# A change to a kernel

A Trainium2 kernel in raw Bass. Each change is traced through the code before it is run; then its result is given, and at the end why.

## The inputs

From the reference program:

~~~python
kernel_name = 'mk_decoder_preln_d1_seqx_r8_2435d9'
~~~

The reference program's inputs, by name, type and shape:

~~~text
x: float32 [1, 1024, 128]
ctx_1024: float32 [1, 6404, 128]
mask_BxSxS2_ik0: int32 [1, 1024, 6404]
L0_attn_W_q: float32 [128, 128]
L0_attn_W_k: float32 [128, 128]
L0_attn_W_v: float32 [128, 128]
L0_attn_W_o: float32 [128, 128]
L0_attn_W_down_kv: float32 [128, 32]
L0_attn_W_up_k: float32 [32, 128]
L0_attn_W_up_v: float32 [32, 128]
L0_xattn_W: float32 [128, 128]
L0_xattn_b: float32 [128]
L0_ffn_w_gate: float32 [352, 128]
L0_ffn_w_up: float32 [352, 128]
L0_ffn_w_down: float32 [128, 352]
~~~

## The kernel

This version passes the check below. Parts that the changes do not touch are left out, as marked.

~~~python
from contextlib import ExitStack
import numpy as np
import concourse.bass as bass
from concourse import mybir
ALU = mybir.AluOpType
ACT = mybir.ActivationFunctionType
AX = mybir.AxisListType
F32 = mybir.dt.float32
BF16 = mybir.dt.bfloat16
I32 = mybir.dt.int32
F32R = mybir.dt.float32r
P = 128
BANK = 512
HEADS = 16
LAMBDA_DECAY = 0.01
NEG = -1000000.0
LN_EPS = 1e-5
BLOCK = 16
PARTS = 3
SLOTS = 2 * PARTS - 1
CLEAR_ROW = 64
ONES_PAIR = 1.0 + 127.0 * 2.0 ** -16
MATH_ROWS = 112
SHIFT_ROW = 112
FULL_ROWS = SHIFT_ROW + PARTS
HG = 4
VW = 32
def decoder_layer(nc, x, ctx, mask, w_q, w_k, w_v, w_o, w_down_kv, w_up_k, w_up_v,
                  xw, xb, w_gate, w_up, w_down, out):
    S, D = x.shape[1], x.shape[2]
    S2 = ctx.shape[1]
    DL = w_down_kv.shape[1]
    FF = w_gate.shape[0]
    HD = D // HEADS
    NT = S // P
    NG = HEADS // HG
    NH = S // BANK
    TPB = BANK // P
    NK = -(-S2 // P)
    NKF = S2 // P
    KREM = S2 - NKF * P
    NC = -(-S2 // BANK)
    MP = 2 * BANK
    NMP = -(-S2 // MP)
    NF = -(-FF // P)
    SCALE = float(D) ** -0.5
    MID_TOKEN = S // 2
    ROUNDER = 1.5 * 2.0 ** 22
    TIE_DOWN = 1.0 - 2.0 ** -22
    NKW = FF // P
    assert FF > NKW * P
    assert D == P and HD == 8 and KREM > 0
    UNITS = HG * TPB
    BLKS = NH * NT
    PAIRS = NG * BLKS // 2
    PU = 2 * HG + 1
    MAX_LEAD = 7
    MEM_FRONT = 19
    SCALE_UNITS = (28, 36, 44)
    QUANT_PAIR = 3
    MEM_UNIT = 8
    MEM_LAG = 2
    EARLY_PAIR = PAIRS - 4
    EARLY_J = 4
    EARLY_MASKS = 6
    WARM_UP = 28
    KEEP_WARM = 4
    TAIL_NORM = 40
    TAIL_HIDDEN = 46
    LEAD = 7
    with ExitStack() as stack:
        def sb(name, shape, dt=F32):
            return stack.enter_context(nc.sbuf_tensor(name, shape, dt))
        def sem(name):
            return stack.enter_context(nc.semaphore(name))
        PS = stack.enter_context(nc.psum_tensor("banks", [P, 8, BANK], F32))
        k_scratch = nc.dram_tensor("key_parts", [2, SLOTS, HD, HEADS, S], BF16, kind="Internal").ap()
        q_scratch = nc.dram_tensor("query_parts", [2, NH, PARTS, HD, HEADS, BANK], BF16, kind="Internal").ap()
        ident = sb("ident", [P, P])
        wq_sb = sb("wq_sb", [P, D]); wo_sb = sb("wo_sb", [P, D])
        xw_sb = sb("xw_sb", [P, D]); xwT = sb("xwT", [P, D]); xb_sb = sb("xb_sb", [P, 1])
# ... lines 82 to 89 left out
        row_max = sb("row_max", [P, NG * NH * UNITS])
# ... lines 91 to 95 left out
        EXP_W = 2 * BANK
        NE = -(-S2 // EXP_W)
        esum = sb("esum", [P, NT, NE]); rden = sb("rden", [P, NT])
        with ExitStack() as first_stack:
            def sb0(name, shape, dt=F32):
                return first_stack.enter_context(nc.sbuf_tensor(name, shape, dt))
# ... lines 102 to 112 left out
        NB = 2
        with ExitStack() as self_stack:
            def sb1(name, shape, dt=F32):
                return self_stack.enter_context(nc.sbuf_tensor(name, shape, dt))
# ... lines 117 to 121 left out
        OPB = 4 * HG * S // 2
# ... lines 123 to 128 left out
        NRING = 4
        mring = sb("mring", [P, NRING, MP], I32)
        mask_0 = sb("mask_0", [P, 3, BANK], I32)
        MEM_CUTS = (0, 13, 26, 39, NK)
        EM = NC + EARLY_MASKS
        assert NRING * MP == NT * HEADS * VW
        def operand(buf, which):
            return ops[buf][:, which, :, :]
        QL, KL, QU, KU = range(4)
        SPLIT_ORDER = (KL, QL, QU, KU)
        turn_of = SPLIT_ORDER.index
        def queries(buf, which, half):
            return ops[buf][:, which, :, :].rearrange("p h n -> p (h n)").rearrange(
                "p (a h n) -> p a h n", a=NH, h=HG)[:, half, :, :]
        def early_mask_room(n):
            i, w = n % EARLY_MASKS, chunk(n % NC)[1]
            return mask_0[:, i, 0:w] if i < 3 else pT[:, i - 3, 0:w].bitcast(I32)
        def mask_piece_of(n):
            return (n // NC - 1) * NMP + n % NC // 2 - EARLY_MASKS // 2
        def early_slot(n, j):
            return (n - EARLY_PAIR) * PU + j - EARLY_J
        EARLY_SLOTS = (PAIRS - EARLY_PAIR) * PU - EARLY_J
        def early_rows(s):
            return {0: 0, 1: 1, 4: 2, 9: 3}.get(s)
        def early_step(s):
            return {2: (0, 1), 3: (0, 2), 5: (0, 4), 7: (0, 5), 8: (0, 6), 10: (0, 7),
                    11: (1, 1), 13: (1, 2), 15: (1, 4), 18: (1, 5), 20: (1, 6), 22: (1, 7)}.get(s)
        def early_logits(s):
            c = -(-12 * (s - 12) // 19)
            return c if s >= 12 and c < NC and 12 + 19 * c // 12 == s else None
        def early_mask(n, j):
            return {(28, 4): 0, (28, 6): 1, (28, 8): 2, (29, 0): 3, (29, 2): 4, (29, 4): 5,
                    (30, 4): 6, (30, 6): 7, (30, 8): 8, (31, 0): 9, (31, 2): 10, (31, 4): 11, (31, 6): 12}.get((n, j))
        def row_bank(t):
            return 7 if t < 4 or t % 2 == 1 else 5
        def logits_sb(t):
            return (logits_0, logits_1)[t % 2]
        def ffn_weights():
            both = wg_raw[:, :, :].rearrange("p (a n) d -> p a (n d)", a=2)
            return ((both[:, 0, :], NF * D // BLOCK), (both[:, 1, :], NF * D // BLOCK), (wd_raw[:, :], FF // BLOCK))
        def weight_room(i):
            nb = ffn_weights()[i][1]
            small = turnT[:, :, :].rearrange("p a n -> p (a n)").rearrange("p (w a n) -> p w a n", w=4, a=2)
            return [small[:, i, 0, 0:nb], small[:, i, 1, 0:nb]] + [
                a[:, 0:nb * BLOCK] for a in (wguT[:, :, :].rearrange("p a n -> p (a n)"),
                                             wdT[:, :, :].rearrange("p j n -> p (j n)"),
                                             hT[:, :, :].rearrange("p j n -> p (j n)"))]
# ... lines 176 to 179 left out
        assert MEM_FRONT + NG * NH * BANK // D == NK
        def first_mem(k, rows):
            return mem_front[0:rows, k, :] if k < MEM_FRONT else mem_back[0:rows, k - MEM_FRONT, :]
        def spare_rows(b, w):
            return ops[b][CLEAR_ROW:P, w, :, :].rearrange("p h n -> p (h n)").bitcast(F32)
        flat = lambda a: a.rearrange("p a b -> p (a b)")
        e_minus, e_plus = flat(probs[:, 0:2, :]), flat(probs[:, 2:4, :])
        scaled = [probs[:, 4, :], probs[:, 5, :]]
# ... lines 188 to 199 left out
        s_mid = sem("mid_ready"); s_lo = sem("lo_ready"); s_scr = [sem(f"scratch_written_{w}") for w in range(4)]
        s_op = [[sem(f"lower_operands_loaded_{b}") for b in range(NB)], [sem(f"upper_operands_loaded_{b}") for b in range(NB)]]
        s_scr0 = sem("first_half_written"); s_op0 = sem("first_half_operands_loaded"); s_mt = sem("memT_psum_ready"); s_mtc = sem("memT_psum_taken")
        s_vclear = sem("v_ext_cleared")
        dch = sem("vector_chain")
        s_mx = sem("max_scores_ready"); s_mxd = sem("max_scores_taken")
        s_mT = sem("maxT_ready"); s_sp = sem("shift_split"); s_sh = [sem("shift_loaded_0"), sem("shift_loaded_1")]
        s_st = sem("scoresT_ready"); s_p = sem("probs_ready"); s_sel = sem("diag_selected")
        s_pv = sem("pv_block_done"); s_pu = sem("pv_diag_done"); s_ot = sem("oT_taken")
        s_o1 = sem("o_rows_ready"); s_o2 = sem("attn_rows_ready"); s_o3 = sem("attnT_psum"); s_o4 = sem("attnT_ready")
        s_o5 = sem("wo_ready"); s_o6 = sem("x2_var_ready"); s_o7 = sem("x2_rstd_ready"); s_o8 = sem("x2n_ready")
# ... lines 211 to 223 left out
        block = stack.enter_context(nc.Block())
        def unit(b, i):
            half, pair, odd = b // NT, b % NT // 2, b % 2
            head = i // 2 + 2 * ((i + odd) % 2)
            on = i % 2 == 0
            return head, (half if on else 1 - half) * TPB + pair, half
        def max_slot(mu):
            return (mu + max(mu - 1, 0) // UNITS) % 2
        def rows_slot(hg):
            return (hg + 1) % 2
        NMASK = (NT - 1) * NMP - EARLY_MASKS // 2
        def mask_tile(n):
            return (n + EARLY_MASKS // 2) // NMP + 1
        def attn_turn(t, c):
            first = NC - LEAD + 1
            return (t + 3, c - first) if c >= first else (t + 2, c + NC - first)
        def chunk(c):
            return c * BANK, min(BANK, S2 - c * BANK)
        def tiles_of(c):
            return [(k, min(P, S2 - k * P)) for k in range(c * TPB, min((c + 1) * TPB, NK))]
        def logits_bank(n):
            return 4 + n % 2 if n < NC else n % 2
        def down_bank(t):
            return 6 if t == NT - 1 else 7
        def up_bank(t):
            return 6 if t == NT - 1 else 7
        def store(sp, t):
            sp.wait_ge(s_f12, t + 1)
            sp.dma_start(out[0, t * P:(t + 1) * P, :], x_sb[:, t, :]).then_inc(s_out, 16)
        @block.sync
        def _(sp):
            sp.dma_start(x_sb[:, :, :], x[0].rearrange("(t p) d -> p t d", p=P)).then_inc(s_x, 16)
            for dst, src in ((wq_sb, w_q), (xw_sb, xw), (wo_sb, w_o)):
                sp.dma_start(dst[:, :], src).then_inc(s_w, 16)
            sp.dma_start(xb_sb[:, :], xb.rearrange("(p a) -> p a", a=1)).then_inc(s_w, 16)
            def store_parts(w):
                if w in (KL, KU):
                    for part, ready in ((0, s_hi), (1, s_mid), (2, s_lo)):
                        sp.wait_ge(ready, NH * (turn_of(w) + 1))
                        for slot in range(part, SLOTS, PARTS):
                            sp.dma_start(k_scratch[w // 2, slot].rearrange("d h n -> (d h) n"),
                                         parts_sb[:, w, part, :]).then_inc(s_scr[w], 16)
                    return
                for half in range(NH):
                    sp.wait_ge(s_lo, NH * turn_of(w) + half + 1)
                    sp.dma_start(q_scratch[w // 2, half].rearrange("a d h n -> (d h) a n"),
                                 parts_sb[:, w, :, half * BANK:(half + 1) * BANK]).then_inc(
                                     s_scr0 if w == QL and half == 0 else s_scr[w], 16)
            def load_operand(g, w):
                if g == 0:
                    sp.wait_ge(s_scr[w], 16 * (SLOTS if w in (KL, KU) else 1 if w == QL else NH))
                if g < NB:
                    sp.wait_ge(s_spare[g], 2 + 2 * g)
                if g == 0 and w in (QL, QU):
                    sp.wait_ge(s_qz, 2)
                for s in range(PARTS):
                    rows = operand(g % NB, w)[s * PARTS * HD:(s + 1) * PARTS * HD, :, :]
                    if w in (KL, KU):
                        src = k_scratch[w // 2, s:s + PARTS, :, g * HG:(g + 1) * HG].rearrange("a d h n -> (a d) h n")
                    else:
                        rows = rows.rearrange("p h n -> p (h n)").rearrange("p (a m) -> p a m", a=NH)
                        src = q_scratch[w // 2, :, :, :, g * HG:(g + 1) * HG].rearrange("f a d h n -> (a d) f (h n)")
                    sp.dma_start(rows, src).then_inc(s_op0 if g == 0 and w == KL else s_op[w // 2][g % NB], 16)
            def load_first_queries(half):
                sp.wait_ge(s_spare[0], 2)
                sp.wait_ge(s_qz, 2)
                if half == 0:
                    sp.wait_ge(s_scr0, 16)
                else:
                    sp.wait_ge(s_scr[QL], 16)
                for s in range(PARTS):
                    rows = queries(0, QL, half)[s * PARTS * HD:(s + 1) * PARTS * HD, :, :]
                    sp.dma_start(rows.rearrange("p h n -> p (h n)"),
                                 q_scratch[0, half, :, :, 0:HG].rearrange("a d h n -> (a d) (h n)")).then_inc(
                                     s_op0 if half == 0 else s_op[0][0], 16)
            def load_mem(i):
                k0, k1 = MEM_CUTS[i], min(MEM_CUTS[i + 1], NKF)
                sp.dma_start(mem[:, k0:k1, :], ctx[0, k0 * P:k1 * P].rearrange("(t p) d -> p t d", p=P)).then_inc(s_mem[i], 16)
                if k1 < MEM_CUTS[i + 1]:
                    sp.dma_start(mem[0:KREM, NKF, :], ctx[0, NKF * P:S2]).then_inc(s_mem[i], 16)
            def load_early_mask(n):
                t, c = n // NC, n % NC
                k0, kw = chunk(c)
                if n >= EARLY_MASKS:
                    sp.wait_ge(s_mu, n - EARLY_MASKS + 1)
                sp.dma_start(early_mask_room(n), mask[0, t * P:(t + 1) * P, k0:k0 + kw]).then_inc(s_me[n % EARLY_MASKS], 16)
            def load_mask(n):
                t, m = (n + EARLY_MASKS // 2) // NMP + 1, (n + EARLY_MASKS // 2) % NMP
                w = min(MP, S2 - m * MP)
                if n >= NRING:
                    sp.wait_ge(s_mu, EM + n - NRING + 1)
                sp.dma_start(mring[:, n % NRING, 0:w],
                             mask[0, t * P:(t + 1) * P, m * MP:m * MP + w]).then_inc(s_mk[n % NRING], 16)
            def load_shift(hg):
                g, half = hg // NH, hg % NH
                sp.wait_ge(s_sp, hg + 1)
                for w in (QL, QU):
                    for i in range(PARTS):
                        row = queries(g % NB, w, half)[SHIFT_ROW + i:SHIFT_ROW + i + 1, :, :]
                        sp.dma_start(row.rearrange("p h (t q) -> p (h t) q", q=P),
                                     shift_parts[:, i, :]).then_inc(s_sh[hg % 2], 16)
            sp.dma_start(mem_front[:, :, :], ctx[0, 0:MEM_FRONT * P].rearrange("(t p) d -> p t d", p=P)).then_inc(s_mf, 16)
            sp.dma_start(mem_back[:, 0:NKF - MEM_FRONT, :],
# ... lines 327 to 376 left out
            def link(ins):
                chain[0] += 1
                ins.then_inc(s_pool, 1)
                pool.wait_ge(s_pool, chain[0])
# ... lines 381 to 433 left out
            def rstd_of(t, ready, done):
                pool.wait_ge(ready, t + 1)
                pool.tensor_tensor(rstd[:, t:t + 1], mv[:, t, 1:2], half_neg[:, t:t + 1], ALU.pow).then_inc(done, 1)
                pool.wait_ge(done, t + 1)
            def early_mask_piece(n):
                pool.wait_ge(s_me[n % EARLY_MASKS], 16 * (n // EARLY_MASKS + 1))
                src = early_mask_room(n)
                pool.tensor_scalar(src.bitcast(F32), src, -1.0, -NEG, ALU.add, ALU.mult).then_inc(s_ma, 1)
                pool.wait_ge(s_ma, n + 1)
            def mask_piece(n):
                w = min(MP, S2 - (n + EARLY_MASKS // 2) % NMP * MP)
                pool.wait_ge(s_mk[n % NRING], 16 * (n // NRING + 1))
                src = mring[:, n % NRING, 0:w]
                pool.tensor_scalar(src.bitcast(F32), src, -1.0, -NEG, ALU.add, ALU.mult).then_inc(s_ma, 1)
                pool.wait_ge(s_ma, EM + n + 1)
# ... lines 449 to 486 left out
        def _(act):
# ... lines 488 to 509 left out
            def high_and_middle(w):
                for half in range(NH):
                    cols = slice(half * BANK, (half + 1) * BANK)
                    act.wait_ge(s_scaled, NH * turn_of(w) + half + 1)
                    act.activation(parts_sb[:, w, 0, cols], scaled[half], ACT.Copy).then_inc(s_hi, 1)
                for half in range(NH):
                    cols = slice(half * BANK, (half + 1) * BANK)
                    act.wait_ge(s_rem, NH * turn_of(w) + half + 1)
                    act.activation(parts_sb[:, w, 1, cols], scaled[half], ACT.Copy).then_inc(s_mid, 1)
            high_and_middle(KL)
            high_and_middle(QL)
# ... lines 521 to 532 left out
            def mem_high(c):
                k0, kw = chunk(c)
                act.wait_ge(s_mt, c + 1)
                if c == 0:
                    act.wait_ge(s_scr0, 16)
                    for w in range(4):
                        act.wait_ge(s_scr[w], 16 * (SLOTS if w in (KL, KU) else 1 if w == QL else NH))
                act.activation(memT_hi[:, k0:k0 + kw], PS[:, c % 4, 0:kw], ACT.Copy).then_inc(s_mhi, 1)
            def mem_low(c):
                k0, kw = chunk(c)
                act.wait_ge(s_mls, c + 1)
                act.activation(memT_lo[:, k0:k0 + kw], PS[:, c % 4, 0:kw], ACT.Copy).then_inc(s_mlo, 1)
# ... lines 545 to 549 left out
            def take_oT(half):
                act.wait_ge(s_pu, NT // 2 * (half + 1))
                act.activation(oT[:, half, :], PS[:, 3, :], ACT.Copy).then_inc(s_ot, 1)
# ... lines 553 to 584 left out
            def exp_piece(t, e):
                act.wait_ge(s_nm, t + 1)
                w = min(EXP_W, S2 - e * EXP_W)
                y = logits_sb(t)[:, e * EXP_W:e * EXP_W + w]
                act.activation(y, y, ACT.Exp, bias=neg_max[:, t:t + 1],
                               accum_out=esum[:, t, e:e + 1]).then_inc(s_e, 1)
            def take_pT(t, c):
                n = t * NC + c
                act.wait_ge(s_pt, n + 1)
                if n >= 3:
                    act.wait_ge(s_ov, n - 2)
                full = [k for k, kw in tiles_of(c) if kw == P]
                o = len(full) * P
                last = act.activation(pT[:, n % 3, 0:o], PS[:, 2 + n % 2, 0:o], ACT.Copy)
                if len(full) < len(tiles_of(c)):
                    last = act.activation(pT[0:KREM, n % 3, o:o + P], PS[0:KREM, 2 + n % 2, o:o + P], ACT.Copy)
                last.then_inc(s_pc, 1)
            def ffn_weight(n):
                act.wait_ge(s_fwt, n + 1)
                if n < 2 * NF:
                    i, j = n // NF, n % NF
                    w = min(P, FF - j * P)
                    act.activation(wguT[:, i, j * P:j * P + w], PS[:, 7, 0:w], ACT.Copy).then_inc(s_fwc, 1)
                else:
                    for j in range(NF):
                        w = min(P, FF - j * P)
                        last = act.activation(wdT[0:w, j, :], PS[0:w, 7, j * P:(j + 1) * P], ACT.Copy)
                    last.then_inc(s_fwc, 1)
# ... lines 613 to 646 left out
        def _(dve):
            chain = [0]
            def link(ins):
                chain[0] += 1
                ins.then_inc(dch, 1)
                dve.wait_ge(dch, chain[0])
            def moments(t, src):
                link(dve.bn_stats(stats[:, t, :], src))
                link(dve.bn_aggr(mv[:, t, :], stats[:, t, :]))
# ... lines 656 to 673 left out
            def scale_operand(w, half):
                b, scale = (2, SCALE) if w in (QL, QU) else (0, 1.0)
                e = e_minus if w in (QL, KU) else e_plus
                dve.wait_ge(s_kq, half + 1 + (NH if w in (QL, QU) else 0))
                if turn_of(w) > 0:
                    dve.wait_ge(s_lo, NH * turn_of(w) + half - 1)
                dve.scalar_tensor_tensor(scaled[half], PS[:, b + half, :], scale, e[:, half * BANK:(half + 1) * BANK],
                                         ALU.mult, ALU.mult).then_inc(s_scaled, 1)
            dve.wait_ge(s_tab, 2)
            for w in SPLIT_ORDER:
# ... lines 684 to 688 left out
                for half in range(NH):
                    cols = slice(half * BANK, (half + 1) * BANK)
                    dve.wait_ge(s_hi, NH * turn_of(w) + half + 1)
                    dve.tensor_tensor(scaled[half], scaled[half], parts_sb[:, w, 0, cols], ALU.subtract).then_inc(s_rem, 1)
                for half in range(NH):
                    cols = slice(half * BANK, (half + 1) * BANK)
                    dve.wait_ge(s_mid, NH * turn_of(w) + half + 1)
                    dve.tensor_tensor(parts_sb[:, w, 2, cols], scaled[half], parts_sb[:, w, 1, cols], ALU.subtract).then_inc(s_lo, 1)
            def max_unit(mu):
                qt = (mu // UNITS) % NH * TPB + mu % TPB
                dve.wait_ge(s_mx, mu + 1)
                off = S - P - qt * P
                rows = PS[:, 4 + 2 * max_slot(mu):6 + 2 * max_slot(mu), :].rearrange("p a b -> p (a b)")
                dve.tensor_tensor_reduce(out=rows, in0=rows,
                                         in1=decay[:, off:off + S], scale=1.0, scalar=-3.0e38,
                                         op0=ALU.mult, op1=ALU.max,
                                         accum_out=row_max[:, mu:mu + 1]).then_inc(s_mxd, 1)
            def weight_scales(i):
                x, nb = ffn_weights()[i]
                sc, inv = weight_room(i)[0:2]
                dve.wait_ge(s_fw, 80)
                link(dve.tensor_reduce(sc, x.rearrange("p (b k) -> p b k", k=BLOCK), axis=AX.X, op=ALU.max,
                                       apply_absolute_value=True))
                link(dve.tensor_scalar(sc, sc, 1.0 / 6.0, 1e-12, ALU.mult, ALU.max))
                link(dve.reciprocal(inv, sc))
                dve.tensor_scalar(inv, inv, TIE_DOWN, None, ALU.mult).then_inc(s_fsc, 1)
            def shift_split(g):
                dve.wait_ge(s_mT, g + 1)
                src = PS[0:UNITS, 4 + 2 * rows_slot(g), 0:P]
                if g >= 1:
                    dve.wait_ge(s_sh[(g - 1) % 2], 16 * 2 * PARTS * ((g - 1) // 2 + 1))
                link(dve.tensor_scalar(shift_parts[:, 0, :], src, -1.0, None, ALU.mult))
                link(dve.scalar_tensor_tensor(shift_r[:, 0, :], src, -1.0, shift_parts[:, 0, :], ALU.mult, ALU.subtract))
                link(dve.tensor_copy(shift_parts[:, 1, :], shift_r[:, 0, :]))
                dve.tensor_tensor(shift_parts[:, 2, :], shift_r[:, 0, :], shift_parts[:, 1, :], ALU.subtract).then_inc(s_sp, 1)
            dve.wait_ge(s_tab, 3)
            def attn_rows(t):
                dve.wait_ge(s_o1, t + 1)
                rows = PS[:, row_bank(t), :].rearrange("p (h v) -> p h v", v=VW)
                link(dve.reciprocal(head_rcp[:, :], rows[:, :, HD]))
                dve.tensor_tensor(xn[:, t, :].rearrange("p (h d) -> p h d", d=HD), rows[:, :, 0:HD],
                                  head_rcp[:, :].unsqueeze(2).broadcast_to([P, HEADS, HD]), ALU.mult).then_inc(s_o2, 1)
                dve.wait_ge(s_o2, t + 1)
# ... lines 732 to 745 left out
            def max_turn(mu):
                if mu >= UNITS and mu % UNITS == 1 and mu < NG * NH * UNITS + UNITS:
                    shift_split(mu // UNITS - 1)
                if mu < NG * NH * UNITS:
                    max_unit(mu)
# ... lines 751 to 778 left out
            def finish_tile(t):
                dve.wait_ge(s_e, NE * (t + 1))
                link(dve.tensor_reduce(rden[:, t:t + 1], esum[:, t, :], axis=AX.X, op=ALU.add))
                link(dve.reciprocal(rden[:, t:t + 1], rden[:, t:t + 1]))
                dve.wait_ge(s_ov, NC * (t + 1))
                dve.scalar_tensor_tensor(x_sb[:, t, :], PS[:, 4 + t % 2, 0:D], rden[:, t:t + 1], x_sb[:, t, :],
                                         ALU.mult, ALU.add).then_inc(s_x3, 1)
                dve.wait_ge(s_x3, t + 1)
# ... lines 787 to 857 left out
        def _(pe):
            def mm(o, a, b, start=True, stop=True, alone=False):
                return pe.matmul(o, a, b, start=start, stop=stop, skip_group_check=alone)
            pe.wait_ge(s_ident, 1)
            def keep_warm(n, bank=3):
                for _ in range(n):
                    pe.transpose(PS[:, bank, 0:P], ident[:, :], ident[:, :])
# ... lines 865 to 874 left out
            pe.wait_ge(s_wc, 2)
            mm(PS[:, 6, 0:2 * D], wkvT, w_lift).then_inc(s_wp, 1)
            keep_warm(KEEP_WARM)
            for t in range(NT):
                if t % TPB == 0:
                    pe.wait_ge(s_xn, t // TPB + 1)
                last = pe.transpose(PS[:, 4 + t // TPB, (t % TPB) * P:(t % TPB + 1) * P], xn[:, t, :], ident[:, :])
                if t % TPB == TPB - 1:
# ... lines 883 to 885 left out
            for i in range(NH):
                pe.wait_ge(s_xTc, i + 1)
                mm(PS[:, i, :], w_rec[:, 0:D], cols(xT, i)).then_inc(s_kq, 1)
            for i in range(NH):
                mm(PS[:, 2 + i, :], wq_dh, cols(xT, i)).then_inc(s_kq, 1)
            for t in range(NT):
                last = mm(PS[:, 6 + t // TPB, (t % TPB) * P:(t % TPB + 1) * P], xT[:, t * P:(t + 1) * P], w_rec[:, D:2 * D])
            last.then_inc(s_v, 1)
            pe.transpose(PS[:, 4, 0:P], xw_sb[:, :], ident[:, :]).then_inc(s_xwp, 1)
            def max_unit(mu):
                hg, h = mu // UNITS, mu % UNITS // TPB
                g, qt = hg // NH, hg % NH * TPB + mu % TPB
                if hg >= 1 and mu % UNITS == 1:
                    pe.wait_ge(s_mxd, mu)
                elif hg >= 1 and mu % UNITS == 2:
                    pe.wait_ge(s_sp, hg)
                elif mu >= 2:
                    pe.wait_ge(s_mxd, mu - 1)
                if mu % UNITS == 0 and hg % NH == 0:
                    if hg == 0:
                        pe.wait_ge(s_op0, 16 * 2 * PARTS)
                    else:
                        pe.wait_ge(s_op[0][g % NB], 16 * 2 * PARTS * (g // NB + 1) - (16 * PARTS if g % NB == 0 else 0))
                    pe.wait_ge(s_spare[g % NB], 2 + 2 * (g % NB))
                if mu == UNITS:
                    pe.wait_ge(s_op[0][0], 16 * PARTS)
                ql, kl = queries(g % NB, QL, hg % NH), operand(g % NB, KL)
                j = mu % TPB
                for i in range(NH):
                    last = mm(PS[:, 4 + 2 * max_slot(mu) + i, :], ql[0:MATH_ROWS, h, j * P:(j + 1) * P],
                              kl[0:MATH_ROWS, h, i * BANK:(i + 1) * BANK])
                last.then_inc(s_mx, 1)
            def max_rows(g):
                pe.wait_ge(s_mxd, UNITS * (g + 1))
                pe.transpose(PS[0:UNITS, 4 + 2 * rows_slot(g), 0:P], row_max[:, g * UNITS:(g + 1) * UNITS], ident[:, :]).then_inc(s_mT, 1)
            def scores(n, j):
                u = n * PU + j
                gb = 2 * n + j // HG % 2
                g, b = gb // BLKS, gb % BLKS
                if j == 0 and gb % NT == 0:
                    hg = gb // NT
                    if b == 0:
                        pe.wait_ge(s_op[1][g % NB], 16 * 6 * (g // NB + 1))
                    pe.wait_ge(s_sh[hg % 2], 16 * 2 * PARTS * (hg // 2 + 1))
                if u >= 3:
                    pe.wait_ge(s_p, u - 2)
                bank = PS[:, u % 3, :]
                half = b // NT
                def side(kq, h, kt, cols, **more):
                    qs, ks = (QL, KL) if kq == "lower" else (QU, KU)
                    return mm(bank[:, cols] if kq != "diag" else bank[:, h * P:(h + 1) * P],
                              operand(g % NB, ks)[0:FULL_ROWS, h, kt * P:(kt + 1) * P],
                              queries(g % NB, qs, half)[0:FULL_ROWS, h, cols], **more)
                if j == 2 * HG:
                    kt = half * TPB + b % NT // 2
                    d0 = kt % TPB * P
                    for h in range(HG):
                        last = side("diag", h, kt, slice(d0, d0 + P), start=(h == 0), alone=True)
                elif j % 2 == 1:
                    h, kt, _ = unit(b, j % HG)
                    last = side("lower" if kt < half * TPB else "upper", h, kt, slice(0, BANK))
                else:
                    h, kt, _ = unit(b, j % HG)
                    d0 = kt % TPB * P
                    last = side("lower", h, kt, slice(d0, BANK))
                    if d0 > 0:
                        last = side("upper", h, kt, slice(0, d0), start=False, alone=True)
                last.then_inc(s_st, 1)
            def pv(gb):
                g, b = gb // BLKS, gb % BLKS
                pe.wait_ge(s_p, gb // 2 * PU + gb % 2 * HG + HG)
                pe.wait_ge(s_sel, gb // 2 * 5 + gb % 2 * 2 + 2)
                if b % NT == 0 and gb > 0:
                    pe.wait_ge(s_ot, gb // NT)
                for i in range(HG):
                    h, kt, _ = unit(b, i)
                    last = pe.matmul(PS[h * VW:(h + 1) * VW, 3, :], v_ext[:, kt, g * HG + h, :],
                                     probs[:, (gb % 2) * HG + i, :], start=(b % NT == 0), stop=(b % NT == NT - 1),
                                     skip_group_check=True)
                last.then_inc(s_pv, 1)
            def pv_diag(n):
                g, b = 2 * n // BLKS, 2 * n % BLKS
                kt = b // NT * TPB + b % NT // 2
                d0 = kt % TPB * P
                pe.wait_ge(s_sel, (n + 1) * 5)
                for h in range(HG):
                    last = pe.matmul(PS[h * VW:(h + 1) * VW, 3, d0:d0 + P], v_ext[:, kt, g * HG + h, :],
                                     probs[:, 2 * HG + n % 2, h * P:(h + 1) * P], start=False, stop=True, skip_group_check=True)
                last.then_inc(s_pu, 1)
            def mem_tiles(c):
                if c == 0:
                    pe.wait_ge(s_mf, 16)
                if c == MEM_FRONT // TPB:
                    pe.wait_ge(s_mb, 32)
                if c >= 4:
                    pe.wait_ge(s_mlo, c - 3)
                for k, kw in tiles_of(c):
                    j = k % TPB
                    last = pe.matmul(PS[:, c % 4, j * P:j * P + kw], first_mem(k, kw), ident[0:kw, 0:kw],
                                     start=(j == 0), stop=True, is_transpose=True, skip_group_check=True)
                last.then_inc(s_mt, 1)
            def mem_rest(c):
                k0, kw = chunk(c)
                pe.wait_ge(s_mhi, c + 1)
                pe.matmul(PS[:, c % 4, 0:kw], ident_n, memT_hi[:, k0:k0 + kw], start=False, stop=True,
                          skip_group_check=True).then_inc(s_mls, 1)
            pe.wait_ge(s_vt, 1)
            pe.wait_ge(s_xwc, 1)
            pe.wait_ge(s_idc, 1)
            pe.wait_ge(s_tab, 3)
            def max_turn(mu):
                behind = mu % UNITS if mu >= UNITS else UNITS
                if behind == 1 and mu < NG * NH * UNITS + UNITS:
                    max_rows(mu // UNITS - 1)
                    return
                first = mu - 1 if behind in (2, 3) else mu
                last = mu - 1 if behind == 2 else mu
                if mu < NG * NH * UNITS:
                    for m in range(first, last + 1):
                        max_unit(m)
            def attn_rows(t):
                if t % TPB == 0:
                    pe.wait_ge(s_ot, NG * NH - NH + t // TPB + 1)
                if t == 0:
                    pe.wait_ge(s_mxd, NG * NH * UNITS)
                    pe.wait_ge(s_sp, NG * NH)
                elif t < 4:
                    pe.wait_ge(s_o2, t)
                elif t == 4:
                    pe.wait_ge(s_lt, NC)
                else:
                    pe.wait_ge(s_o2, t - 1)
                for g in range(NG):
                    last = pe.transpose(PS[:, row_bank(t), g * P:(g + 1) * P],
                                        oT[:, g * NH + t // TPB, (t % TPB) * P:(t % TPB + 1) * P], ident[:, :])
                last.then_inc(s_o1, 1)
# ... lines 1022 to 1051 left out
            def early(n, j):
                s = early_slot(n, j)
                if early_rows(s) is not None:
                    attn_rows(early_rows(s))
                if early_step(s):
                    attn_step(*early_step(s))
                if early_logits(s) is not None:
                    logits(early_logits(s))
# ... lines 1060 to 1067 left out
            for n in range(PAIRS):
                mu = UNITS + MAX_LEAD + 4 * n
                scores(n, 0)
                early(n, 0)
                max_turn(mu)
                scores(n, 1)
                early(n, 1)
                if n > 0:
                    pv(2 * n - 1)
                scores(n, 2)
                early(n, 2)
                max_turn(mu + 1)
                scores(n, 3)
                early(n, 3)
                if n > 0:
                    pv_diag(n - 1)
                scores(n, 4)
                early(n, 4)
                max_turn(mu + 2)
                scores(n, 5)
                early(n, 5)
                scores(n, 6)
                early(n, 6)
                pv(2 * n)
                scores(n, 7)
                early(n, 7)
                max_turn(mu + 3)
                scores(n, 8)
                early(n, 8)
            pv(NG * BLKS - 1)
            pv_diag(PAIRS - 1)
            def probs_T(t, c):
                n = t * NC + c
                if n >= 2:
                    pe.wait_ge(s_pc, n - 1)
                pe.wait_ge(s_e, t * NE + c * BANK // EXP_W + 1)
                for k, kw in tiles_of(c):
                    j = k % TPB
                    last = pe.transpose(PS[0:kw, 2 + n % 2, j * P:(j + 1) * P],
                                        logits_sb(t)[:, k * P:k * P + kw], ident[:, :])
                last.then_inc(s_pt, 1)
# ... lines 1109 to 1192 left out
_INS = ["x", "ctx_1024", "mask_BxSxS2_ik0", "L0_attn_W_q", "L0_attn_W_k", "L0_attn_W_v", "L0_attn_W_o",
        "L0_attn_W_down_kv", "L0_attn_W_up_k", "L0_attn_W_up_v", "L0_xattn_W", "L0_xattn_b",
        "L0_ffn_w_gate", "L0_ffn_w_up", "L0_ffn_w_down"]
def kernel(**inputs):
# ... lines 1197 to 1200 left out
    for name in _INS:
        a = np.ascontiguousarray(inputs[name])
        arrays[f"in_{name}"] = a
        args.append(nc.dram_tensor(f"in_{name}", a.shape, mybir.dt.from_np(a.dtype), kind="ExternalInput").ap())
    shape = inputs["x"].shape
    out = nc.dram_tensor("out_0", shape, F32, kind="ExternalOutput").ap()
# ... lines 1207 to 1210 left out
~~~

## The check

Each version is built for the chip and then run in the instruction-level simulator with its race detector on. The run must end, and the outputs must be finite and agree with the reference within bounds. A version can fail by a data race, a semaphore race, a deadlock, NaN or inf, wrong values, a read of memory that it has not written, or a refusal by the build. The simulator fills memory that was never written with NaN and refuses most reads of bytes that still belong to an earlier tile.

## Change 1, to the kernel above

~~~diff
--- before.py
+++ after.py
@@ -17,13 +17,14 @@
 LN_EPS = 1e-5
 BLOCK = 16
 PARTS = 3
-SLOTS = 2 * PARTS - 1
-CLEAR_ROW = 64
+SLOTS = PARTS * (PARTS + 1) // 2
 ONES_PAIR = 1.0 + 127.0 * 2.0 ** -16
-MATH_ROWS = 112
-SHIFT_ROW = 112
+ROW_HALF = 64
+MATH_ROWS = 60
+SHIFT_ROW = 60
 FULL_ROWS = SHIFT_ROW + PARTS
 HG = 4
+HH = HG // 2
 VW = 32
 def decoder_layer(nc, x, ctx, mask, w_q, w_k, w_v, w_o, w_down_kv, w_up_k, w_up_v,
                   xw, xb, w_gate, w_up, w_down, out):
@@ -75,7 +76,7 @@
             return stack.enter_context(nc.semaphore(name))
         PS = stack.enter_context(nc.psum_tensor("banks", [P, 8, BANK], F32))
         k_scratch = nc.dram_tensor("key_parts", [2, SLOTS, HD, HEADS, S], BF16, kind="Internal").ap()
-        q_scratch = nc.dram_tensor("query_parts", [2, NH, PARTS, HD, HEADS, BANK], BF16, kind="Internal").ap()
+        q_scratch = nc.dram_tensor("query_parts", [2, NH, SLOTS, HD, HEADS, BANK], BF16, kind="Internal").ap()
         ident = sb("ident", [P, P])
         wq_sb = sb("wq_sb", [P, D]); wo_sb = sb("wo_sb", [P, D])
         xw_sb = sb("xw_sb", [P, D]); xwT = sb("xwT", [P, D]); xb_sb = sb("xb_sb", [P, 1])
@@ -133,13 +134,23 @@
         EM = NC + EARLY_MASKS
         assert NRING * MP == NT * HEADS * VW
         def operand(buf, which):
-            return ops[buf][:, which, :, :]
+            return ops[buf][:, which, 0:HH, :]
         QL, KL, QU, KU = range(4)
         SPLIT_ORDER = (KL, QL, QU, KU)
         turn_of = SPLIT_ORDER.index
         def queries(buf, which, half):
-            return ops[buf][:, which, :, :].rearrange("p h n -> p (h n)").rearrange(
-                "p (a h n) -> p a h n", a=NH, h=HG)[:, half, :, :]
+            return ops[buf][:, which, 0:HH, :].rearrange("p h n -> p (h n)").rearrange(
+                "p (a h n) -> p a h n", a=NH, h=HH)[:, half, :, :]
+        KEY_SLOTS = (slice(1, 6, 2), slice(0, 5, 4), slice(2, 3))
+        QUERY_SLOTS = (slice(0, 3), slice(3, 5), slice(5, 6))
+        assert SLOTS == 6
+        def row_half(r, rows):
+            return slice(ROW_HALF * r, ROW_HALF * r + rows)
+        def max_place(mu):
+            r, m = mu % 2, mu % UNITS // 2
+            return 2 * r + m // TPB, m % TPB
+        def stores_of(w):
+            return PARTS * (NH if w == QU else 1)
         def early_mask_room(n):
             i, w = n % EARLY_MASKS, chunk(n % NC)[1]
             return mask_0[:, i, 0:w] if i < 3 else pT[:, i - 3, 0:w].bitcast(I32)
@@ -181,7 +192,7 @@
         def first_mem(k, rows):
             return mem_front[0:rows, k, :] if k < MEM_FRONT else mem_back[0:rows, k - MEM_FRONT, :]
         def spare_rows(b, w):
-            return ops[b][CLEAR_ROW:P, w, :, :].rearrange("p h n -> p (h n)").bitcast(F32)
+            return ops[b][:, w, 0:HH, :].rearrange("p h n -> p (h n)").bitcast(F32)
         flat = lambda a: a.rearrange("p a b -> p (a b)")
         e_minus, e_plus = flat(probs[:, 0:2, :]), flat(probs[:, 2:4, :])
         scaled = [probs[:, 4, :], probs[:, 5, :]]
@@ -204,7 +215,7 @@
         dch = sem("vector_chain")
         s_mx = sem("max_scores_ready"); s_mxd = sem("max_scores_taken")
         s_mT = sem("maxT_ready"); s_sp = sem("shift_split"); s_sh = [sem("shift_loaded_0"), sem("shift_loaded_1")]
-        s_st = sem("scoresT_ready"); s_p = sem("probs_ready"); s_sel = sem("diag_selected")
+        s_st = sem("scoresT_ready"); s_dg = sem("first_diagonal_scores"); s_p = sem("probs_ready"); s_sel = sem("diag_selected")
         s_pv = sem("pv_block_done"); s_pu = sem("pv_diag_done"); s_ot = sem("oT_taken")
         s_o1 = sem("o_rows_ready"); s_o2 = sem("attn_rows_ready"); s_o3 = sem("attnT_psum"); s_o4 = sem("attnT_ready")
         s_o5 = sem("wo_ready"); s_o6 = sem("x2_var_ready"); s_o7 = sem("x2_rstd_ready"); s_o8 = sem("x2n_ready")
@@ -224,7 +235,7 @@
         block = stack.enter_context(nc.Block())
         def unit(b, i):
             half, pair, odd = b // NT, b % NT // 2, b % 2
-            head = i // 2 + 2 * ((i + odd) % 2)
+            head = 2 * (i // 2) + (i + odd) % 2
             on = i % 2 == 0
             return head, (half if on else 1 - half) * TPB + pair, half
         def max_slot(mu):
@@ -260,41 +271,43 @@
                 if w in (KL, KU):
                     for part, ready in ((0, s_hi), (1, s_mid), (2, s_lo)):
                         sp.wait_ge(ready, NH * (turn_of(w) + 1))
-                        for slot in range(part, SLOTS, PARTS):
-                            sp.dma_start(k_scratch[w // 2, slot].rearrange("d h n -> (d h) n"),
-                                         parts_sb[:, w, part, :]).then_inc(s_scr[w], 16)
+                        to = k_scratch[w // 2, KEY_SLOTS[part]].rearrange("a d h n -> (d h) a n")
+                        sp.dma_start(to, parts_sb[:, w, part, :].unsqueeze(1).broadcast_to(list(to.shape))).then_inc(s_scr[w], 16)
                     return
-                for half in range(NH):
-                    sp.wait_ge(s_lo, NH * turn_of(w) + half + 1)
-                    sp.dma_start(q_scratch[w // 2, half].rearrange("a d h n -> (d h) a n"),
-                                 parts_sb[:, w, :, half * BANK:(half + 1) * BANK]).then_inc(
-                                     s_scr0 if w == QL and half == 0 else s_scr[w], 16)
+                for part, ready in ((0, s_hi), (1, s_mid), (2, s_lo)):
+                    for half in range(NH):
+                        sp.wait_ge(ready, NH * turn_of(w) + half + 1)
+                        to = q_scratch[w // 2, half, QUERY_SLOTS[part]].rearrange("a d h n -> (d h) a n")
+                        src = parts_sb[:, w, part, half * BANK:(half + 1) * BANK]
+                        sp.dma_start(to, src.unsqueeze(1).broadcast_to(list(to.shape))).then_inc(
+                            s_scr0 if w == QL and half == 0 else s_scr[w], 16)
             def load_operand(g, w):
                 if g == 0:
-                    sp.wait_ge(s_scr[w], 16 * (SLOTS if w in (KL, KU) else 1 if w == QL else NH))
+                    sp.wait_ge(s_scr[w], 16 * stores_of(w))
                 if g < NB:
                     sp.wait_ge(s_spare[g], 2 + 2 * g)
                 if g == 0 and w in (QL, QU):
                     sp.wait_ge(s_qz, 2)
-                for s in range(PARTS):
-                    rows = operand(g % NB, w)[s * PARTS * HD:(s + 1) * PARTS * HD, :, :]
+                for r in range(2):
+                    rows = operand(g % NB, w)[row_half(r, SLOTS * HD), :, :]
+                    heads = slice(g * HG + r * HH, g * HG + (r + 1) * HH)
                     if w in (KL, KU):
-                        src = k_scratch[w // 2, s:s + PARTS, :, g * HG:(g + 1) * HG].rearrange("a d h n -> (a d) h n")
+                        src = k_scratch[w // 2, :, :, heads].rearrange("a d h n -> (a d) h n")
                     else:
                         rows = rows.rearrange("p h n -> p (h n)").rearrange("p (a m) -> p a m", a=NH)
-                        src = q_scratch[w // 2, :, :, :, g * HG:(g + 1) * HG].rearrange("f a d h n -> (a d) f (h n)")
+                        src = q_scratch[w // 2, :, :, :, heads].rearrange("f a d h n -> (a d) f (h n)")
                     sp.dma_start(rows, src).then_inc(s_op0 if g == 0 and w == KL else s_op[w // 2][g % NB], 16)
             def load_first_queries(half):
                 sp.wait_ge(s_spare[0], 2)
                 sp.wait_ge(s_qz, 2)
                 if half == 0:
-                    sp.wait_ge(s_scr0, 16)
+                    sp.wait_ge(s_scr0, 16 * PARTS)
                 else:
-                    sp.wait_ge(s_scr[QL], 16)
-                for s in range(PARTS):
-                    rows = queries(0, QL, half)[s * PARTS * HD:(s + 1) * PARTS * HD, :, :]
+                    sp.wait_ge(s_scr[QL], 16 * PARTS)
+                for r in range(2):
+                    rows = queries(0, QL, half)[row_half(r, SLOTS * HD), :, :]
                     sp.dma_start(rows.rearrange("p h n -> p (h n)"),
-                                 q_scratch[0, half, :, :, 0:HG].rearrange("a d h n -> (a d) (h n)")).then_inc(
+                                 q_scratch[0, half, :, :, r * HH:(r + 1) * HH].rearrange("a d h n -> (a d) (h n)")).then_inc(
                                      s_op0 if half == 0 else s_op[0][0], 16)
             def load_mem(i):
                 k0, k1 = MEM_CUTS[i], min(MEM_CUTS[i + 1], NKF)
@@ -319,8 +332,8 @@
                 sp.wait_ge(s_sp, hg + 1)
                 for w in (QL, QU):
                     for i in range(PARTS):
-                        row = queries(g % NB, w, half)[SHIFT_ROW + i:SHIFT_ROW + i + 1, :, :]
-                        sp.dma_start(row.rearrange("p h (t q) -> p (h t) q", q=P),
+                        rows = queries(g % NB, w, half)[SHIFT_ROW + i:P:ROW_HALF, :, :]
+                        sp.dma_start(rows.rearrange("p h (t q) -> p (h t) q", q=P),
                                      shift_parts[:, i, :]).then_inc(s_sh[hg % 2], 16)
             sp.dma_start(mem_front[:, :, :], ctx[0, 0:MEM_FRONT * P].rearrange("(t p) d -> p t d", p=P)).then_inc(s_mf, 16)
             sp.dma_start(mem_back[:, 0:NKF - MEM_FRONT, :],
@@ -534,9 +547,9 @@
                 k0, kw = chunk(c)
                 act.wait_ge(s_mt, c + 1)
                 if c == 0:
-                    act.wait_ge(s_scr0, 16)
+                    act.wait_ge(s_scr0, 16 * PARTS)
                     for w in range(4):
-                        act.wait_ge(s_scr[w], 16 * (SLOTS if w in (KL, KU) else 1 if w == QL else NH))
+                        act.wait_ge(s_scr[w], 16 * stores_of(w))
                 act.activation(memT_hi[:, k0:k0 + kw], PS[:, c % 4, 0:kw], ACT.Copy).then_inc(s_mhi, 1)
             def mem_low(c):
                 k0, kw = chunk(c)
@@ -695,14 +708,15 @@
                     dve.wait_ge(s_mid, NH * turn_of(w) + half + 1)
                     dve.tensor_tensor(parts_sb[:, w, 2, cols], scaled[half], parts_sb[:, w, 1, cols], ALU.subtract).then_inc(s_lo, 1)
             def max_unit(mu):
-                qt = (mu // UNITS) % NH * TPB + mu % TPB
+                hg, (h, j) = mu // UNITS, max_place(mu)
+                qt, col = hg % NH * TPB + j, hg * UNITS + h * TPB + j
                 dve.wait_ge(s_mx, mu + 1)
                 off = S - P - qt * P
                 rows = PS[:, 4 + 2 * max_slot(mu):6 + 2 * max_slot(mu), :].rearrange("p a b -> p (a b)")
                 dve.tensor_tensor_reduce(out=rows, in0=rows,
                                          in1=decay[:, off:off + S], scale=1.0, scalar=-3.0e38,
                                          op0=ALU.mult, op1=ALU.max,
-                                         accum_out=row_max[:, mu:mu + 1]).then_inc(s_mxd, 1)
+                                         accum_out=row_max[:, col:col + 1]).then_inc(s_mxd, 1)
             def weight_scales(i):
                 x, nb = ffn_weights()[i]
                 sc, inv = weight_room(i)[0:2]
@@ -892,9 +906,9 @@
                 last = mm(PS[:, 6 + t // TPB, (t % TPB) * P:(t % TPB + 1) * P], xT[:, t * P:(t + 1) * P], w_rec[:, D:2 * D])
             last.then_inc(s_v, 1)
             pe.transpose(PS[:, 4, 0:P], xw_sb[:, :], ident[:, :]).then_inc(s_xwp, 1)
-            def max_unit(mu):
-                hg, h = mu // UNITS, mu % UNITS // TPB
-                g, qt = hg // NH, hg % NH * TPB + mu % TPB
+            def max_wait(mu):
+                hg = mu // UNITS
+                g = hg // NH
                 if hg >= 1 and mu % UNITS == 1:
                     pe.wait_ge(s_mxd, mu)
                 elif hg >= 1 and mu % UNITS == 2:
@@ -903,29 +917,52 @@
                     pe.wait_ge(s_mxd, mu - 1)
                 if mu % UNITS == 0 and hg % NH == 0:
                     if hg == 0:
-                        pe.wait_ge(s_op0, 16 * 2 * PARTS)
+                        pe.wait_ge(s_op0, 16 * 2 * 2)
                     else:
-                        pe.wait_ge(s_op[0][g % NB], 16 * 2 * PARTS * (g // NB + 1) - (16 * PARTS if g % NB == 0 else 0))
+                        pe.wait_ge(s_op[0][g % NB], 16 * 2 * 2 * (g // NB + 1) - (16 * 2 if g % NB == 0 else 0))
                     pe.wait_ge(s_spare[g % NB], 2 + 2 * (g % NB))
                 if mu == UNITS:
-                    pe.wait_ge(s_op[0][0], 16 * PARTS)
-                ql, kl = queries(g % NB, QL, hg % NH), operand(g % NB, KL)
-                j = mu % TPB
-                for i in range(NH):
-                    last = mm(PS[:, 4 + 2 * max_slot(mu) + i, :], ql[0:MATH_ROWS, h, j * P:(j + 1) * P],
-                              kl[0:MATH_ROWS, h, i * BANK:(i + 1) * BANK])
-                last.then_inc(s_mx, 1)
+                    pe.wait_ge(s_op[0][0], 16 * 2)
+            def max_half(mu, i):
+                if i == 0:
+                    max_wait(mu)
+                hg, (h, j) = mu // UNITS, max_place(mu)
+                ql, kl = queries(hg // NH % NB, QL, hg % NH), operand(hg // NH % NB, KL)
+                rows = row_half(h // HH, MATH_ROWS)
+                ins = mm(PS[:, 4 + 2 * max_slot(mu) + i, :], ql[rows, h % HH, j * P:(j + 1) * P],
+                         kl[rows, h % HH, i * BANK:(i + 1) * BANK])
+                if i == NH - 1:
+                    ins.then_inc(s_mx, 1)
             def max_rows(g):
                 pe.wait_ge(s_mxd, UNITS * (g + 1))
                 pe.transpose(PS[0:UNITS, 4 + 2 * rows_slot(g), 0:P], row_max[:, g * UNITS:(g + 1) * UNITS], ident[:, :]).then_inc(s_mT, 1)
+            def diagonal_scores(n, r):
+                u = n * PU + 2 * HG
+                g, b = 2 * n // BLKS, 2 * n % BLKS
+                half = b // NT
+                kt = half * TPB + b % NT // 2
+                d0 = kt % TPB * P
+                if r == 0:
+                    pe.wait_ge(s_p, u - 2)
+                else:
+                    pe.wait_ge(s_dg, n + 1)
+                rows = row_half(r, FULL_ROWS)
+                for h in range(HH):
+                    last = mm(PS[:, u % 3, (r * HH + h) * P:(r * HH + h + 1) * P],
+                              operand(g % NB, KU)[rows, h, kt * P:(kt + 1) * P],
+                              queries(g % NB, QU, half)[rows, h, d0:d0 + P], start=(r == 0 and h == 0), alone=True)
+                last.then_inc(s_dg if r == 0 else s_st, 1)
             def scores(n, j):
+                if j == 2 * HG:
+                    diagonal_scores(n, 1)
+                    return
                 u = n * PU + j
                 gb = 2 * n + j // HG % 2
                 g, b = gb // BLKS, gb % BLKS
                 if j == 0 and gb % NT == 0:
                     hg = gb // NT
                     if b == 0:
-                        pe.wait_ge(s_op[1][g % NB], 16 * 6 * (g // NB + 1))
+                        pe.wait_ge(s_op[1][g % NB], 16 * 2 * 2 * (g // NB + 1))
                     pe.wait_ge(s_sh[hg % 2], 16 * 2 * PARTS * (hg // 2 + 1))
                 if u >= 3:
                     pe.wait_ge(s_p, u - 2)
@@ -933,15 +970,10 @@
                 half = b // NT
                 def side(kq, h, kt, cols, **more):
                     qs, ks = (QL, KL) if kq == "lower" else (QU, KU)
-                    return mm(bank[:, cols] if kq != "diag" else bank[:, h * P:(h + 1) * P],
-                              operand(g % NB, ks)[0:FULL_ROWS, h, kt * P:(kt + 1) * P],
-                              queries(g % NB, qs, half)[0:FULL_ROWS, h, cols], **more)
-                if j == 2 * HG:
-                    kt = half * TPB + b % NT // 2
-                    d0 = kt % TPB * P
-                    for h in range(HG):
-                        last = side("diag", h, kt, slice(d0, d0 + P), start=(h == 0), alone=True)
-                elif j % 2 == 1:
+                    return mm(bank[:, cols],
+                              operand(g % NB, ks)[row_half(h // HH, FULL_ROWS), h % HH, kt * P:(kt + 1) * P],
+                              queries(g % NB, qs, half)[row_half(h // HH, FULL_ROWS), h % HH, cols], **more)
+                if j % 2 == 1:
                     h, kt, _ = unit(b, j % HG)
                     last = side("lower" if kt < half * TPB else "upper", h, kt, slice(0, BANK))
                 else:
@@ -993,16 +1025,19 @@
             pe.wait_ge(s_xwc, 1)
             pe.wait_ge(s_idc, 1)
             pe.wait_ge(s_tab, 3)
-            def max_turn(mu):
+            def max_turn(mu, steps=range(NH)):
                 behind = mu % UNITS if mu >= UNITS else UNITS
                 if behind == 1 and mu < NG * NH * UNITS + UNITS:
-                    max_rows(mu // UNITS - 1)
+                    if 0 in steps:
+                        max_rows(mu // UNITS - 1)
                     return
                 first = mu - 1 if behind in (2, 3) else mu
                 last = mu - 1 if behind == 2 else mu
                 if mu < NG * NH * UNITS:
                     for m in range(first, last + 1):
-                        max_unit(m)
+                        for i in range(NH):
+                            if (0 if first < last else i) in steps:
+                                max_half(m, i)
             def attn_rows(t):
                 if t % TPB == 0:
                     pe.wait_ge(s_ot, NG * NH - NH + t // TPB + 1)
@@ -1069,29 +1104,34 @@
                 mu = UNITS + MAX_LEAD + 4 * n
                 scores(n, 0)
                 early(n, 0)
-                max_turn(mu)
+                max_turn(mu, (0,))
                 scores(n, 1)
                 early(n, 1)
+                max_turn(mu, (1,))
                 if n > 0:
                     pv(2 * n - 1)
                 scores(n, 2)
                 early(n, 2)
-                max_turn(mu + 1)
+                max_turn(mu + 1, (0,))
                 scores(n, 3)
                 early(n, 3)
+                max_turn(mu + 1, (1,))
                 if n > 0:
                     pv_diag(n - 1)
                 scores(n, 4)
                 early(n, 4)
-                max_turn(mu + 2)
+                max_turn(mu + 2, (0,))
                 scores(n, 5)
                 early(n, 5)
+                max_turn(mu + 2, (1,))
                 scores(n, 6)
                 early(n, 6)
+                max_turn(mu + 3, (0,))
                 pv(2 * n)
                 scores(n, 7)
                 early(n, 7)
-                max_turn(mu + 3)
+                diagonal_scores(n, 0)
+                max_turn(mu + 3, (1,))
                 scores(n, 8)
                 early(n, 8)
             pv(NG * BLKS - 1)
~~~

### Trace

1. Hunks in order.
 - Constants: `SLOTS` 5→6, `CLEAR_ROW` gone, `MATH_ROWS` and `SHIFT_ROW` 60, `FULL_ROWS` 63, `HH` 2.
 - `q_scratch` gains slots.
 - `operand`, `queries` keep two heads of free space and put heads 2, 3 on rows 64 up; `KEY_SLOTS`, `QUERY_SLOTS`, `max_place`, `stores_of` are new.
 - `spare_rows` covers 128 partitions, `0:HH`.
 - New semaphore `s_dg`; `unit` permutes heads.
 - `store_parts`, `load_operand`, `load_first_queries`, `load_shift` rewritten; `mem_high` waits retuned.
 - Vector `max_unit` writes column `col`.
 - Tensor: `max_wait`/`max_half`, `diagonal_scores`, `side`, `max_turn(mu, steps)`, pair loop.

2. Product layout. Part 0 of the keys goes to slots 1, 3, 5; part 1 to 0, 4; part 2 to 2. Query part 0 goes to 0–2, part 1 to 3–4, part 2 to 5. By slot the products are q0k1, q0k0, q0k2, q1k0, q1k1, q2k0. The old nine products lose q1k2, q2k1 and q2k2, about 2^-27 relative or smaller for bf16 thirds. Six slots of 8 make rows 0–47 and 64–111, all written. The value question is settled by size.

3. Rows 48–59, 112–123. Who writes them? `spare_rows` now takes all partitions of `0:HH`, so a fill through it covers rows 48–63 and 112–127. The fill instructions are left out; `ONES_PAIR` is the float32 made of two bf16 ones, which fits keys filled with ones and queries with zeros. Loads overwrite rows 0–47 afterwards: `sp.wait_ge(s_spare[g], 2 + 2 * g)` and `sp.wait_ge(s_qz, 2)` precede them. The old loads already overlapped filled rows 64–71, so these waits already ordered fill and load. Whether `ops` shares bytes with first-stage tensors on rows 0–63 cannot be seen; those lines are left out.

4. Stores. `to` for part 0 is [128, 3, 1024], and the source is [128, 1024] broadcast on the new axis; the Trainium skill, on DMA, allows a repeated source and forbids only a repeated destination. Each destination element is named once. Query waits: QL has turn 1, half 0, so `s_hi` ≥ 3; `high_and_middle(KL)` gave 2 and QL half 0 gives 3. `s_mid` and `s_lo` count alike.
 - Totals: KL 3, KU 3, QL 3 on `s_scr` and 3 on `s_scr0`, QU 6. `stores_of` gives 3, 3, 3, 6, and `s_scr0` is awaited at 48. They agree.

5. Operand loads. KL for g=0 adds 2 increments of 16 to `s_op0`, first queries add 2: 64 = `16 * 2 * 2`. `load_first_queries(1)` gives `s_op[0][0]` 32, awaited at mu = 16. g=1: 64, awaited 64. g=2: 32 + 64 = 96, awaited 64·2 − 32 = 96. g=3: 128. `s_op[1]`: 64 per use, awaited 64·(g//2+1). All are full totals, so no partial DMA count is trusted. Shapes: rows [48, 2, 1024] against `(a d) h n` [48, 2, 1024]; query rows [48, 2, 1024] against `(a d) f (h n)`; both match.

6. `load_shift`. Rows 60:128:64 are 60 and 124; i=2 gives 62 and 126. The destination is [2, 8, 128] in order (row half, h, t, q), that is head·4 + t, which is the source row order h·TPB + j. Six DMAs per hg still give 96. Is it legal that the source is [16, 128]? Element counts are 2048 each, and the earlier call already passed [1, 16, 128] against [16, 128], so rank may differ; whether the builder only counts or squeezes unit dims is not printed. This remains a residual risk. The bytes written (rows 60–62, 124–126) miss the math rows 0–59 and 64–123, so maxima reading QL at the same time do not race.

7. Row tiles in PSUM. The Trainium skill's PSUM page says two TensorE writes from different row tiles of one tiling mode into one bank and quadrant collide. Do any meet?
 - Ordinary scores: one unit uses one head, so "lower" and "upper" share one row half; the next unit has another bank `u % 3`, and reuse waits `s_p >= u - 2`.
 - Maxima: mu and mu+1 alternate halves, but `max_slot` separates their bank pairs; reuse waits `s_mxd`. At the group change mu = 16: slot (16+0)%2 = 0, mu = 17: (17+1)%2 = 0, same slot, and mu%16 == 1 waits `s_mxd >= 17`.
 - Diagonal: both halves write bank (9n+8)%3 = 2; r=1 waits `s_dg >= n + 1`, whose increment sits on the last r=0 matmul. Closed by that wait.

8. Diagonal flags. `start` only at r=0, h=0 clears the bank on all four quadrants; the other three heads write disjoint columns with clear bits and overwrite. Only maxima on banks 4–7 fall between the halves; no other start touches bank 2. `s_st` is incremented once, at r=1, so its count per pair stays 9.

9. `unit`. Even b: heads 0, 1, 2, 3 with 0 and 2 on the diagonal; odd b: 1, 0, 3, 2 with 1 and 3 on it. Every head gets on and off once per pair, and each block holds all four heads, so `start=(b % NT == 0)` in `pv` still opens each quadrant once.

10. Maxima columns. `max_place` at mu=0: (0,0); mu=1: (2,0); mu=8: (1,0); mu=15: (3,3). Vector and tensor engines use the same function, `col` fills 16 distinct columns per group, and `max_rows` waits for all 16.

11. Split turns. For behind = 3, both units run entirely in step 0; behind = 2 gives m = mu−1 in two steps; behind = 1 does `max_rows` in step 0 only. No unit is lost or doubled: n=0, mu=23 runs half 0, `scores(0,1)`, half 1. n=26 runs mu=127, then 129 as `max_rows(7)`. Deadlock question: `scores(n,3)` stands between halves of mu+1 and waits `s_p >= 9n + 1`. That wait needs unit 9n, issued earlier; who increments `s_p` is left out. Each operand of the delayed half was ready at half 0. A cycle would need the vector engine to place that increment behind max mu+1. Its printed max code only needs `s_mx`, and the exponentials belong to ScalarE, so no cycle is shown. `diagonal_scores(n,0)` waits `s_p >= 9n + 6`, units issued long before.

12. Legality. Matmul operands start at partition 0 or 64 with 60 or 63 rows, matching a 64-row tile; row_half(1, 63) ends at 127. No SBUF growth is printed; one semaphore is added.

13. Weighing. Counts, columns, banks and row halves all agree. The riskiest new access is the two-row-half write of one diagonal bank, closed by `pe.wait_ge(s_dg, n + 1)`. What is left is the shift DMA's shape and the wider fill over rows 0–63, neither shown to fail. The forecast is that the version passes.

Verdict before the run: it passes the check (chance of passing: 71 in 100).

### Result

The version passed the check. It also gave the right result on a Trainium2 chip.

## Why change 1 passed

A near version failed with a data race:

~~~text
PsumBankConflict: PSUM bank conflict (core 0): PE WRITE(banks) and the earlier PE WRITE(banks) both use PSUM bank 2, partitions 0-31, and nothing orders them: the earlier instruction is PE instruction #199 and engine PE is only synchronized with PE instructions through #188. PSUM collision: two Tensor Engine matmuls from different row tiles (stationary operands at SBUF partitions 0 and 64, tiling mode 64x128) write the same PSUM bank quadrant (partitions 0-127 and 0-127) without ordering. The PE array runs different row tiles of one tiling mode concurrently; on trn2 this is NRT error 1004 (PSUM_COLLISION) at 4 or more fp32 columns per matmul and silently wrong sums at 1-2 columns.
[cut]
~~~

From that version to this one (the hunks that bear on the fault; one other is left out):

~~~diff
--- before.py
+++ after.py
@@ -216,5 +216,5 @@
         s_mx = sem("max_scores_ready"); s_mxd = sem("max_scores_taken")
         s_mT = sem("maxT_ready"); s_sp = sem("shift_split"); s_sh = [sem("shift_loaded_0"), sem("shift_loaded_1")]
-        s_st = sem("scoresT_ready"); s_p = sem("probs_ready"); s_sel = sem("diag_selected")
+        s_st = sem("scoresT_ready"); s_dg = sem("first_diagonal_scores"); s_p = sem("probs_ready"); s_sel = sem("diag_selected")
         s_pv = sem("pv_block_done"); s_pu = sem("pv_diag_done"); s_ot = sem("oT_taken")
         s_o1 = sem("o_rows_ready"); s_o2 = sem("attn_rows_ready"); s_o3 = sem("attnT_psum"); s_o4 = sem("attnT_ready")
@@ -937,5 +937,24 @@
                 pe.wait_ge(s_mxd, UNITS * (g + 1))
                 pe.transpose(PS[0:UNITS, 4 + 2 * rows_slot(g), 0:P], row_max[:, g * UNITS:(g + 1) * UNITS], ident[:, :]).then_inc(s_mT, 1)
+            def diagonal_scores(n, r):
+                u = n * PU + 2 * HG
+                g, b = 2 * n // BLKS, 2 * n % BLKS
+                half = b // NT
+                kt = half * TPB + b % NT // 2
+                d0 = kt % TPB * P
+                if r == 0:
+                    pe.wait_ge(s_p, u - 2)
+                else:
+                    pe.wait_ge(s_dg, n + 1)
+                rows = row_half(r, FULL_ROWS)
+                for h in range(HH):
+                    last = mm(PS[:, u % 3, (r * HH + h) * P:(r * HH + h + 1) * P],
+                              operand(g % NB, KU)[rows, h, kt * P:(kt + 1) * P],
+                              queries(g % NB, QU, half)[rows, h, d0:d0 + P], start=(r == 0 and h == 0), alone=True)
+                last.then_inc(s_dg if r == 0 else s_st, 1)
             def scores(n, j):
+                if j == 2 * HG:
+                    diagonal_scores(n, 1)
+                    return
                 u = n * PU + j
                 gb = 2 * n + j // HG % 2
@@ -952,13 +971,8 @@
                 def side(kq, h, kt, cols, **more):
                     qs, ks = (QL, KL) if kq == "lower" else (QU, KU)
-                    return mm(bank[:, cols] if kq != "diag" else bank[:, h * P:(h + 1) * P],
+                    return mm(bank[:, cols],
                               operand(g % NB, ks)[row_half(h // HH, FULL_ROWS), h % HH, kt * P:(kt + 1) * P],
                               queries(g % NB, qs, half)[row_half(h // HH, FULL_ROWS), h % HH, cols], **more)
-                if j == 2 * HG:
-                    kt = half * TPB + b % NT // 2
-                    d0 = kt % TPB * P
-                    for h in range(HG):
-                        last = side("diag", h, kt, slice(d0, d0 + P), start=(h == 0), alone=True)
-                elif j % 2 == 1:
+                if j % 2 == 1:
                     h, kt, _ = unit(b, j % HG)
                     last = side("lower" if kt < half * TPB else "upper", h, kt, slice(0, BANK))
@@ -1117,4 +1131,5 @@
                 scores(n, 7)
                 early(n, 7)
+                diagonal_scores(n, 0)
                 max_turn(mu + 3, (1,))
                 scores(n, 8)
~~~

The easiest place to break is the diagonal bank. `row_half` puts heads 0 and 1 at partitions 0 up and heads 2 and 3 at 64 up, so the four diagonal matmuls use two row tiles yet share bank `u % 3`, which for u = 9n + 8 is 2. The Trainium skill's PSUM page gives the deciding rule: TensorE writes from different row tiles of one tiling mode into one bank and quadrant must be ordered by software. The message states the same rule.

The near version ran all four matmuls in one loop, `for h in range(HG): last = side("diag", ...)`, with no wait between h = 1 and h = 2. Its run reports two PE writes to bank 2 with stationary operands at partitions 0 and 64. The pair behind PE instruction #199 is not named; likely it is the first diagonal matmul of the second half against one of the first.

Here `diagonal_scores(n, 0)` attaches `s_dg` to its last matmul, and `diagonal_scores(n, 1)` opens with `pe.wait_ge(s_dg, n + 1)`. Only the first half's first matmul has `start`, so the later columns find clear bits and keep their neighbours. Elsewhere a score unit uses one head, hence one row tile, and changes bank. The maxima alternate row tiles but also bank pairs; where the slot repeats, mu = 17 waits `s_mxd` ≥ 17.

The trace in hindsight. The forecast was right. Step 7 decided it: it asked whether two row tiles meet in one bank and closed the diagonal with `pe.wait_ge(s_dg, n + 1)`, the line whose absence the near run shows. 

Step 3 rested on left-out fill instructions and the layout of `ops`; step 11 on the left-out increment of `s_p`; step 6 left open whether a [2, 8, 128] destination takes a [16, 128] source. The pass settles these for the build and the simulator: the DMA was accepted, no unwritten row was read, and the split turns did not hang. The chip run also gave the right result.

To carry over. When a TensorE operand is packed into two row halves, list every PSUM bank that receives matmuls from both halves, and look for a wait on the first half's last matmul before the second half's first write to the same quadrant.
